# A change to a kernel

A Trainium2 kernel in raw Bass. Each change is traced through the code before it is run; then its result is given, and at the end why.

## The inputs

From the reference program:

~~~python
kernel_name = 'mk_seq_preln_d1_jaxref_r4_6bef95'
~~~

The reference program's inputs, by name, type and shape:

~~~text
L0_attn_x: float32 [16, 512, 256]
L0_attn_Wq: float32 [256, 256]
L0_attn_bq: float32 [256]
L0_attn_Wk: float32 [256, 256]
L0_attn_bk: float32 [256]
L0_attn_Wv: float32 [256, 256]
L0_attn_bv: float32 [256]
L0_attn_Wo: float32 [256, 256]
L0_attn_bo: float32 [256]
L0_attn_J_attn: float32 [16, 16, 16]
L0_attn_lambda_attn: float32 []
L0_ffn_ln_scale: float32 [256]
L0_ffn_ln_bias: float32 [256]
L0_ffn_gate_w: float32 [8, 256]
L0_ffn_Wg: float32 [8, 256, 512]
L0_ffn_Wu: float32 [8, 256, 512]
L0_ffn_Wd: float32 [8, 512, 256]
L0_ffn_sWg: float32 [256, 512]
L0_ffn_sWu: float32 [256, 512]
L0_ffn_sWd: float32 [512, 256]
~~~

## The kernel

This version passes the check below. Parts that the changes do not touch are left out, as marked.

~~~python
import concourse.bass as bass
from concourse import mybir
from contextlib import ExitStack
F32 = mybir.dt.float32
F32R = mybir.dt.float32r
BF16 = mybir.dt.bfloat16
I32 = mybir.dt.int32
ALU = mybir.AluOpType
ACT = mybir.ActivationFunctionType
AX = mybir.AxisListType
P = 128
NB, S, D = 16, 512, 256
H, HD = 16, 16
KT = D // P
TT = S // P
NT = NB * TT
HG = 4
G = H // HG
PG = P // HD
NE, INTER = 8, 512
IT = INTER // P
EPS = 1e-5
MASK = -1e30
NSLOT = 2 * NT + NE - 1
ZR = 3
EARLY = 4
LEAD = 7
STEPS = G * TT
STACK = 3 * 2 * HD
MROW = STACK
LOADS = 16 * 12
PROLOGUE, TAIL = -1, NB
SHARED_FIRST = 9
class Batch:
    def __init__(self, i, off):
        self.i, self.off = i, off
        self.v = off if isinstance(i, int) and i == 0 else i * 2 + off
        self.par = off % 2
        self.fixed = isinstance(i, int)
    def plus(self, k):
        return Batch(self.i, self.off + k)
    def half(self):
        return self.off // 2 if self.fixed else self.i + self.off // 2
    def at_least(self, n):
        return (not self.fixed) or self.off >= n
    def at_most(self, n):
        return (not self.fixed) or self.off <= n
def over_batches(eng, batch):
    batch(Batch(0, PROLOGUE))
    batch(Batch(0, 0))
    with eng.Fori(0, NB // 2 - 2) as i:
        batch(Batch(i, 1))
        batch(Batch(i, 2))
    for last in (NB - 3, NB - 2, NB - 1, TAIL):
        batch(Batch(0, last))
PIECES = [
    (0, 0, "xt", 0, 1), (0, 1, "xt", 1, 1),
    (1, 0, "ot", 3, -1), (1, 1, "mt", 1, 0),
    (2, 0, "k", 0, 1), (2, 1, "k", 1, 1),
    (3, 0, "q", 0, 1), (3, 1, "q", 1, 1),
    (4, 0, "qj", 0, 1), (4, 1, "qj", 1, 1),
    (5, 0, "ot", 0, 0), (5, 1, "mt", 2, 0),
    (6, 1, "v", 0, 1),
    (7, 1, "v", 1, 1),
    (8, 0, "ont", 0, -1),
    (9, 0, "ot", 1, 0), (9, 1, "mt", 3, 0),
    (10, 0, "ont", 1, -1),
    (11, 0, "out", 0, -1),
    (12, 0, "out", 1, -1),
    (13, 0, "ot", 2, 0), (13, 1, "mt", 0, 1),
    (14, 0, "gt", 0, -1), (14, 1, "gt", 1, -1),
    (15, 1, "lg", 0, -1),
]
PER_BATCH = {"xt": 2, "k": 2, "q": 2, "qj": 2, "v": 2, "mt": G, "ot": G, "ont": 2, "out": 2, "gt": 2, "lg": 1}
def piece_exists(b, rel):
    d = b.plus(rel)
    return d.at_least(0) and d.at_most(NB - 1)
def pieces_at(b, n, place):
    found = []
    for at, (step, pl, kind, j, rel) in enumerate(PIECES):
        if step == n and pl == place and piece_exists(b, rel):
            found.append((kind, j, b.plus(rel), piece_before(b, at)))
    return found
def piece_before(b, at):
    for bb, upto in ((b, at), (b.plus(-1), len(PIECES))):
        if bb.fixed and bb.off < PROLOGUE:
            return None
        for _, _, kind, j, rel in reversed(PIECES[:upto]):
            if piece_exists(bb, rel):
                return kind, j, bb.plus(rel)
    return None
def slot(d, g):
    return HG * (2 * d.par + g if g < 2 else 2 + g)
def build(nc, x, wqT, bq, wkT, bk, wvT, bv, woT, bo, J, lam, lns, lnb, gwT, Wg, Wu, Wd, sWg, sWu, sWd, out):
    x_v = x.rearrange("b (t p) d -> b p t d", p=P)
    k_parts = nc.dram_tensor("k_parts", [2, 2, 2, H, HD, S], F32, kind="Internal").ap()
    q_parts = nc.dram_tensor("q_parts", [2, 2, 2, H, HD, S], F32, kind="Internal").ap()
    x1_d = nc.dram_tensor("x1_d", [NB, P, TT, D], F32, kind="Internal").ap()
    ys_d = nc.dram_tensor("ys_d", [NT, P, D], F32, kind="Internal").ap()
    xs_d = nc.dram_tensor("xs_d", [NSLOT * P, D], F32, kind="Internal").ap()
    yo_d = nc.dram_tensor("yo_d", [NSLOT * P, D], F32, kind="Internal").ap()
    top = ExitStack()
    with top:
        def sbt(ctx, name, shape, dt=F32):
            return ctx.enter_context(nc.sbuf_tensor(name, shape, dt))
        ident = sbt(top, "ident", [P, P])
        ones = sbt(top, "ones", [P, P])
        mv2 = sbt(top, "mv2", [P, NT, 2])
        eps = sbt(top, "eps", [P, 1])
        gws = sbt(top, "gws", [P, KT, NE])
        gwb = sbt(top, "gwb", [P, KT, NE])
        logits = sbt(top, "logits", [P, NT, NE])
        xs_zeroed = top.enter_context(nc.semaphore("xs_zeroed"))
        with ExitStack() as c:
            attention_stage(nc, c, sbt, x_v, wqT, bq, wkT, bk, wvT, bv, woT, bo, J, lam,
                            k_parts, q_parts, x1_d, xs_d, ident, ones, mv2, eps, xs_zeroed,
                            lns, lnb, gwT, gws, gwb, logits)
        with ExitStack() as c:
            moe_stages(nc, c, sbt, gws, gwb, logits, Wg, Wu, Wd, sWg, sWu, sWd, out,
                       x1_d, ys_d, xs_d, yo_d, ident, ones, mv2, eps)
def attention_stage(nc, ctx, sbt, x_v, wqT, bq, wkT, bk, wvT, bv, woT, bo, J, lam,
                    k_parts, q_parts, x1_d, xs_d, ident, ones, mv2, eps, xs_zeroed,
                    lns, lnb, gwT, gws, gwb, logits):
    def sb(name, shape, dt=F32):
        return sbt(ctx, name, shape, dt)
    def sem(name):
        return ctx.enter_context(nc.semaphore(name))
    wq = sb("wq", [P, KT, D])
    wk = sb("wk", [P, KT, D])
    wv = sb("wv", [P, KT, D])
    wo = sb("wo", [P, KT, D])
    bq_c = sb("bq_c", [P, 2])
    bk_c = sb("bk_c", [P, 2])
    bv_b = sb("bv_b", [P, D])
    bo_b = sb("bo_b", [P, D])
    lam_b = sb("lam_b", [P, 1])
    jb = sb("jb", [P, 2, P])
    ident_bf = sb("ident_bf", [P, P], BF16)
    mask_bf = sb("mask_bf", [P, P], BF16)
    mv1 = sb("mv1", [P, NT, 2])
    rstd1 = sb("rstd1", [P, NT])
# ... lines 142 to 147 stand in the diff
        bi = sbt(c1, "ln_bi", [P, KT])
        xs1 = sbt(c1, "xs1", [P, EARLY, TT, D])
# ... lines 150 to 155 stand in the diff
        s_st = nc.alloc_semaphore("s_st")
        s_ag = nc.alloc_semaphore("s_ag")
        s_ep = nc.alloc_semaphore("s_ep")
        s_sq = nc.alloc_semaphore("s_sq")
        block = c1.enter_context(nc.Block())
        @block.sync
        def _(sp):
            for r in range(EARLY):
                sp.dma_start(xs1[:, r], x_v[r]).then_inc(s_x[r], 16)
            sp.wait_ge(s_w, 16 * 16)
            sp.nop(nofuse=True)
            sp.wait_ge(s_j, 16 * H)
            sp.nop(nofuse=True)
        @block.scalar
        def _(act):
            for t, src in ((wq, wqT), (wk, wkT), (wv, wvT), (wo, woT)):
                act.dma_start(t[:], src.rearrange("(k p) n -> p k n", p=P)).then_inc(s_w, 16)
            for g in range(2):
                for t, src in ((bq_c, bq), (bk_c, bk)):
                    act.dma_start(t[:, g:g + 1], src[g * P:(g + 1) * P].rearrange("(p o) -> p o", o=1)).then_inc(s_w, 16)
            act.dma_start(bv_b[:], bv.rearrange("(o n) -> o n", o=1).to_broadcast([P, D])).then_inc(s_w, 16)
            act.dma_start(bo_b[:], bo.rearrange("(o n) -> o n", o=1).to_broadcast([P, D])).then_inc(s_w, 16)
            act.dma_start(lam_b[:], lam.rearrange("(o n) -> o n", o=1).to_broadcast([P, 1])).then_inc(s_w, 16)
            act.dma_start(gw[:], gwT.rearrange("(k p) n -> p k n", p=P)).then_inc(s_w, 16)
            for k in range(KT):
                for t, src in ((sc, lns), (bi, lnb)):
                    act.dma_start(t[:, k:k + 1], src[k * P:(k + 1) * P].rearrange("(p o) -> p o", o=1)).then_inc(s_w, 16)
            act.wait_ge(s_jz, 1)
            for h in range(H):
                r = (h % PG) * HD
                act.dma_start(jb[r:r + HD, h // PG, r:r + HD], J[h]).then_inc(s_j, 16)
            act.wait_ge(s_ep, 1)
            act.wait_ge(s_ag, EARLY * TT)
            nc.scalar.activation(rstd1[:, 0:EARLY * TT], mv1[:, 0:EARLY * TT, 1], ACT.Sqrt, bias=eps[:, 0:1]).then_inc(s_sq, 1)
# ... lines 190 to 206 stand in the diff
                nc.gpsimd.tensor_scalar(gwb[:, k], gw[:, k], bi[:, k:k + 1], None, ALU.mult)
            pool.wait_ge(s_j, 16 * H)
            nc.gpsimd.tensor_scalar(jb[:], jb[:], lam_b[:, 0:1], None, ALU.mult).then_inc(s_id, 1)
        @block.vector
        def _(dve):
            nc.vector.memset(eps[:], EPS).then_inc(s_ep, 1)
            for r in range(EARLY):
                dve.wait_ge(s_x[r], 16)
                if r >= 2:
                    dve.wait_ge(s_ag, (r - 1) * TT)
                for t in range(TT):
                    nc.vector.bn_stats(st1[:, r % 2, t], xs1[:, r, t]).then_inc(s_st, 1)
                dve.wait_ge(s_st, (r + 1) * TT)
                for t in range(TT):
                    nc.vector.bn_aggr(mv1[:, r * TT + t], st1[:, r % 2, t]).then_inc(s_ag, 1)
# ... lines 222 to 228 stand in the diff
    th = sb("th", [P, 2, S])
    part = {n: sb("part_" + n, [P, 2, S], F32R) for n in ("kh", "kl", "th", "tl")}
    vt = sb("vt", [P, 2, TT, H, 2 * HD])
    probs = sb("probs", [P, 2, HG, S])
    mx = sb("mx", [P, 2, TT, HG])
    nm = sb("nm", [P, TT, P], F32R)
    mT = sb("mT", [P, S], F32R)
    osb = sb("osb", [P, S])
    rec = sb("rec", [P, TT, HG])
    on = sb("on", [P, 2, TT, D])
    onT = sb("onT", [P, KT, S])
    xres = sb("xres", [P, TT, D])
    st2 = sb("st2", [P, TT, 6])
    mvs = sb("mvs", [P, TT, 2])
    pace = sb("pace", [1, 2])
    ps_rows = [ctx.enter_context(nc.psum_tensor(f"ps_rows{r}", [P, S], F32)) for r in range(2)]
    ps_cols = [ctx.enter_context(nc.psum_tensor(f"ps_cols{r}", [P, 2, S], F32)) for r in range(2)]
    ps_o = ctx.enter_context(nc.psum_tensor("ps_o", [P, S], F32))
    ps_m = ctx.enter_context(nc.psum_tensor("ps_m", [P, S], F32))
    rows_ready = sem("rows_ready")
    max_done = sem("max_done")
    nm_ready = sem("nm_ready")
    nmh_ready = sem("nmh_ready")
    mrow_loaded = sem("mrow_loaded")
    cols_ready = sem("cols_ready")
    exp_done = sem("exp_done")
    sel_done = sem("sel_done")
    pv_done = sem("pv_done")
    o_taken = sem("o_taken")
    ready = {k: sem(k + "_ready") for k in PER_BATCH}
    taken = {k: sem(k + "_taken") for k in PER_BATCH}
    x_loaded = sem("x_loaded")
    xn_ready = sem("xn_ready")
    xres_loaded = sem("xres_loaded")
    xres_ready = sem("xres_ready")
    kth_done = sem("kth_done")
    hi_done = sem("hi_done")
    thi_done = sem("thi_done")
    lo_done = sem("lo_done")
    tlo_done = sem("tlo_done")
    lin_out = [sem(f"lin_out{r}") for r in range(2)]
    tan_out = [sem(f"tan_out{r}") for r in range(2)]
    stack01 = [sem(f"stack01_{r}") for r in range(2)]
    stack23 = [sem(f"stack23_{r}") for r in range(2)]
    rec_ready = sem("rec_ready")
    x1_stored = [sem(f"x1_stored{r}") for r in range(2)]
    st2_ready = sem("st2_ready")
    mvs_ready = sem("mvs_ready")
    const_ready = sem("const_ready")
    ring_loaded = [sem(f"ring_loaded{r}") for r in range(4)]
    st1_ready = sem("st1_ready")
    mv1_ready = sem("mv1_ready")
    root1 = sem("root1")
    rstd1_ready = sem("rstd1_ready")
    ring = [probs[:, r // 2, r % 2 * 2:r % 2 * 2 + 2].rearrange("p h s -> p (h s)").rearrange("p (t d) -> p t d", t=TT)
            for r in range(4)]
    def count(kind, j, b):
        return b.v * PER_BATCH[kind] + j + 1
    def unit(b, n):
        m = n + LEAD
        return b.plus(m // STEPS), (m % STEPS) // TT, m % TT
    block = ctx.enter_context(nc.Block())
    @block.tensor
    def _(pe):
        def piece(b, n, place):
            for kind, j, d, before in pieces_at(b, n, place):
                if before:
                    pe.wait_ge(taken[before[0]], count(*before))
                if kind == "xt":
                    pe.wait_ge(xn_ready, d.v + 1)
                    for t in range(TT):
                        mm = nc.tensor.transpose(ps_m[:, t * P:(t + 1) * P], xn[:, t, j * P:(j + 1) * P], ident[:])
                elif kind in ("k", "q"):
                    pe.wait_ge(taken["xt"], count("xt", 1, d))
                    w = wk if kind == "k" else wq
                    for k in range(KT):
                        mm = nc.tensor.matmul(ps_m[:], w[:, k, j * P:(j + 1) * P], xT[:, k], start=k == 0, stop=k == KT - 1)
                elif kind == "qj":
                    pe.wait_ge(kth_done, d.v * 4 + 3 + j)
                    mm = nc.tensor.matmul(ps_m[:], jb[:, j], th[:, j], start=True, stop=True)
                elif kind == "v":
                    for tt in range(2):
                        t = 2 * j + tt
                        for k in range(KT):
                            mm = nc.tensor.matmul(ps_m[:, tt * D:(tt + 1) * D], xT[:, k, t * P:(t + 1) * P], wv[:, k],
                                                  start=k == 0, stop=k == KT - 1)
                elif kind == "mt":
                    pe.wait_ge(nm_ready, d.v * G + j + 1)
                    for t in range(TT):
                        mm = nc.tensor.transpose(ps_m[:, t * P:(t + 1) * P], nm[:, t].bitcast(F32), ident[:])
                elif kind == "ot":
                    pe.wait_ge(o_taken, d.v * G + j + 1)
                    for t in range(TT):
                        mm = nc.tensor.transpose(ps_m[:, t * P:(t + 1) * P], osb[:, t * P:(t + 1) * P], ident[:])
                elif kind == "ont":
                    pe.wait_ge(taken["ot"], count("ot", G - 1, d))
                    for t in range(TT):
                        mm = nc.tensor.transpose(ps_m[:, t * P:(t + 1) * P], on[:, d.par, t, j * P:(j + 1) * P], ident[:])
                elif kind == "out":
                    pe.wait_ge(taken["ont"], count("ont", 1, d))
                    for tt in range(2):
                        t = 2 * j + tt
                        for k in range(KT):
                            mm = nc.tensor.matmul(ps_m[:, tt * D:(tt + 1) * D], onT[:, k, t * P:(t + 1) * P], wo[:, k],
                                                  start=k == 0, stop=k == KT - 1)
                elif kind == "gt":
                    pe.wait_ge(taken["out"], count("out", 1, d))
                    for t in range(TT):
                        mm = nc.tensor.transpose(ps_m[:, t * P:(t + 1) * P], xres[:, t, j * P:(j + 1) * P], ident[:])
                elif kind == "lg":
                    pe.wait_ge(taken["gt"], count("gt", 1, d))
                    for t in range(TT):
                        for k in range(KT):
                            mm = nc.tensor.matmul(ps_m[:, t * NE:(t + 1) * NE], onT[:, k, t * P:(t + 1) * P], gws[:, k],
                                                  start=k == 0, stop=k == KT - 1)
                mm.then_inc(ready[kind], 1)
        def rows(b, n, h):
            d, g, it = unit(b, n)
            if not (d.at_least(0) and d.at_most(NB - 1)):
                return
            first = d.fixed and d.off == 0 and g == 0 and it == 0 and h < 2
            if g != 1 and it == 0 and h == 0:
                if g == 0:
                    pe.wait_ge(stack01[d.par], (d.half() + 1) * LOADS)
                else:
                    pe.wait_ge(stack23[g - 2], (d.v + 1) * LOADS)
            if not first:
                pe.wait_ge(max_done, d.v * (STEPS * HG) + (g * TT + it) * HG + h - 1)
            hh = slot(d, g) + h
            bank = ps_rows[h % 2]
            nc.tensor.matmul(bank[:, 0:(it + 1) * P], qs[0:STACK, hh, it * P:(it + 1) * P],
                             ks[0:STACK, hh, 0:(it + 1) * P], start=True, stop=False)
            nc.tensor.matmul(bank[:, it * P:(it + 1) * P], ident_bf[:], mask_bf[:], start=False, stop=True)\
                .then_inc(rows_ready, 1)
        def cols(b, n, pair):
            g, jt = n // TT, n % TT
            if pair == 0 and jt == 0:
                pe.wait_ge(mrow_loaded, (b.v * G + g + 1) * 16 * HG)
            if not (b.fixed and b.off == 0 and n == 0):
                pe.wait_ge(exp_done, (b.v * STEPS + n) * 2 + pair - 1)
            for e in range(2):
                hh = slot(b, g) + 2 * pair + e
                mm = nc.tensor.matmul(ps_cols[pair][:, e, jt * P:S], ks[0:MROW + 2, hh, jt * P:(jt + 1) * P],
                                      qs[0:MROW + 2, hh, jt * P:S], start=True, stop=True)
            mm.then_inc(cols_ready, 1)
        def pv(b, n):
            g, jt = n // TT, n % TT
            pe.wait_ge(sel_done, b.v * STEPS + n + 1)
            if n == 0:
                pe.wait_ge(taken["v"], count("v", 1, b))
            if jt == 0 and not (b.fixed and b.off == 0 and g == 0):
                pe.wait_ge(o_taken, b.v * G + g)
            for h in range(HG):
                mm = nc.tensor.matmul(ps_o[2 * HD * h:2 * HD * (h + 1), jt * P:S], vt[:, b.par, jt, g * HG + h],
                                      probs[:, n % 2, h, jt * P:S], start=jt == 0, stop=jt == TT - 1)
            mm.then_inc(pv_done, 1)
# ... lines 385 to 390 stand in the diff
                rows(b, n, 1)
                piece(b, n, 0)
                rows(b, n, 2)
                if att:
                    cols(b, n, 1)
                rows(b, n, 3)
                if n > 0 and att:
                    pv(b, n - 1)
# ... lines 399 to 405 stand in the diff
        def piece(b, n, place):
            for kind, j, d, _ in pieces_at(b, n, place):
                if kind == "xt":
                    act.wait_ge(ready[kind], count(kind, j, d))
                    nc.scalar.activation(xT[:, j], ps_m[:], ACT.Copy).then_inc(taken[kind], 1)
                elif kind in ("k", "q"):
                    c = 0 if kind == "k" else 2
                    act.wait_ge(taken[kind], count(kind, j, d))
                    if kind == "k":
                        if d.at_least(1):
                            act.wait_ge(ready["qj"], d.v * 2 + j - 1)
                    else:
                        act.wait_ge(tlo_done, d.v * 2 + 1 + j)
                    nc.scalar.activation(th[:, j], lin[:, j], ACT.Tanh, scale=1.0 if kind == "k" else 4.0)\
                        .then_inc(kth_done, 1)
                    if kind == "q" or d.at_least(1):
                        act.wait_ge(lin_out[j], (d.v * 2 + c // 2) * 32)
                    nc.scalar.activation(part["kh"][:, j], lin[:, j], ACT.Copy).then_inc(hi_done, 1)
                    if kind == "k":
                        if d.at_least(1):
                            act.wait_ge(tan_out[j], d.v * 64)
                        act.wait_ge(kth_done, d.v * 4 + j + 1)
                        nc.scalar.activation(part["th"][:, j], th[:, j], ACT.Copy).then_inc(thi_done, 1)
                elif kind == "qj":
                    act.wait_ge(ready[kind], count(kind, j, d))
                    act.wait_ge(tan_out[j], d.v * 64 + 32)
                    nc.scalar.activation(part["th"][:, j], ps_m[:], ACT.Copy).then_inc(thi_done, 1)
                elif kind == "mt":
                    act.wait_ge(ready[kind], count(kind, j, d))
                    if j > 0 or d.at_least(1):
                        act.wait_ge(mrow_loaded, (d.v * G + j) * 16 * HG)
                    nc.scalar.activation(mT[0:2 * HG], ps_m[0:2 * HG], ACT.Copy).then_inc(taken[kind], 1)
                elif kind in ("ont", "gt"):
                    act.wait_ge(ready[kind], count(kind, j, d))
                    nc.scalar.activation(onT[:, j], ps_m[:], ACT.Copy).then_inc(taken[kind], 1)
        def exps(b, n, pair):
            g, jt = n // TT, n % TT
            act.wait_ge(cols_ready, (b.v * STEPS + n) * 2 + pair + 1)
            if pair == 0 and not (b.fixed and b.off == 0 and n < 2):
                act.wait_ge(pv_done, b.v * STEPS + n - 1)
            nc.scalar.activation(probs[:, n % 2, 2 * pair:2 * pair + 2, jt * P:S], ps_cols[pair][:, :, jt * P:S],
                                 ACT.Exp).then_inc(exp_done, 1)
        def o_copy(b, g):
            act.wait_ge(pv_done, b.v * STEPS + (g + 1) * TT)
            if g > 0 or b.at_least(1):
                act.wait_ge(ready["ot"], b.v * G + g)
            nc.scalar.activation(osb[:], ps_o[:], ACT.Copy).then_inc(o_taken, 1)
        def batch(b):
            att = b.at_least(0) and b.at_most(NB - 1)
            for n in range(STEPS):
                if b.fixed and b.off == PROLOGUE and n == 14:
                    act.wait_ge(mv1_ready, NB - EARLY)
                    nc.scalar.activation(rstd1[:, EARLY * TT:], mv1[:, EARLY * TT:, 1], ACT.Sqrt, bias=eps[:, 0:1]).then_inc(root1, 1)
                if att:
                    exps(b, n, 0)
                piece(b, n, 0)
                if att:
                    exps(b, n, 1)
                if n % TT == 0:
                    if n > 0 and att:
                        o_copy(b, n // TT - 1)
                    if n == 0 and b.at_least(1):
                        o_copy(b.plus(-1), G - 1)
                piece(b, n, 1)
        over_batches(act, batch)
    @block.vector
    def _(dve):
        def layer_norm(d):
            dve.wait_ge(x_loaded, (d.v + 1) * 16)
            for t in range(TT):
                if d.fixed:
                    m, r = mv1[:, d.off * TT + t, 0:1], rstd1[:, d.off * TT + t:d.off * TT + t + 1]
                else:
                    m = mv1[:, bass.ds(d.v * TT + t, 1), 0]
                    r = rstd1[:, bass.ds(d.v * TT + t, 1)]
                ts = nc.vector.tensor_scalar(xn[:, t], xn[:, t], m, r, ALU.subtract, ALU.mult)
            ts.then_inc(xn_ready, 1)
        def maximum(b, n, h):
            d, g, it = unit(b, n)
            if not (d.at_least(0) and d.at_most(NB - 1)):
                return
            gb = g % 2
            dve.wait_ge(rows_ready, d.v * (STEPS * HG) + (g * TT + it) * HG + h + 1)
            nc.vector.tensor_reduce(mx[:, gb, it, h:h + 1], ps_rows[h % 2][:, 0:(it + 1) * P], AX.X, ALU.max)\
                .then_inc(max_done, 1)
            if it == TT - 1 and h == HG - 1:
                dve.wait_ge(max_done, d.v * (STEPS * HG) + (g + 1) * TT * HG)
                if g > 0 or d.at_least(1):
                    dve.wait_ge(ready["mt"], d.v * G + g)
                pair = nm[:, :, 0:2 * HG].rearrange("p t (h two) -> p t h two", two=2)
# ... lines 496 to 500 left out
        def piece(b, n, place):
            for kind, j, d, _ in pieces_at(b, n, place):
                if kind in ("xt", "mt", "ont", "gt"):
# ... lines 504 to 513 left out
                elif kind == "qj":
# ... lines 515 to 525 left out
                elif kind == "ot":
                    pso = ps_m[:].rearrange("p (t h e) -> p t h e", t=TT, h=HG)
                    nc.vector.reciprocal(rec[:], pso[:, :, :, HD]).then_inc(rec_ready, 1)
                    dve.wait_ge(rec_ready, d.v * G + j + 1)
                    nc.vector.tensor_tensor(
                        on[:, d.par, :, j * HG * HD:(j + 1) * HG * HD].rearrange("p t (h e) -> p t h e", h=HG),
                        pso[:, :, :, 0:HD], rec[:].unsqueeze(3).to_broadcast([P, TT, HG, HD]), ALU.mult)\
                        .then_inc(taken[kind], 1)
                elif kind == "lg":
                    at = d.v * TT
                    nc.vector.tensor_copy(logits[:, at:at + TT] if d.fixed else logits[:, bass.ds(at, TT)],
# ... lines 537 to 540 left out
                    nc.vector.tensor_tensor(x1, ps_m[:].rearrange("p (t e) -> p t e", t=2), x1, ALU.add)\
                        .then_inc(taken[kind], 1)
        def statistics(d, t):
            if t == 0 or t == 2:
                dve.wait_ge(taken["out"], count("out", t // 2, d))
            nc.vector.bn_stats(st2[:, t], xres[:, t]).then_inc(st2_ready, 1)
            if t == TT - 1:
                dve.wait_ge(st2_ready, (d.v + 1) * TT)
                nc.vector.tensor_copy(pace_v[:], eps[0:1])
                for k in range(TT):
                    s_ = nc.vector.bn_aggr(mvs[:, k], st2[:, k])
                s_.then_inc(mvs_ready, 1)
                dve.wait_ge(mvs_ready, d.v + 1)
                at = d.v * TT
                nc.vector.tensor_copy(mv2[:, at:at + TT] if d.fixed else mv2[:, bass.ds(at, TT)], mvs[:])
        def statistics1(k):
            dve.wait_ge(ring_loaded[k % 4], (k // 4 + 1) * 16)
            if k >= 2:
                dve.wait_ge(mv1_ready, k - 1)
            for t in range(TT):
                nc.vector.bn_stats(st1[:, k % 2, t], ring[k % 4][:, t]).then_inc(st1_ready, 1)
            dve.wait_ge(st1_ready, (k + 1) * TT)
            for t in range(TT):
                a = nc.vector.bn_aggr(mv1[:, (EARLY + k) * TT + t], st1[:, k % 2, t])
            a.then_inc(mv1_ready, 1)
        def batch(b):
            for n in range(STEPS):
                if b.fixed and b.off == PROLOGUE and n < NB - EARLY:
                    statistics1(n)
                if b.fixed and b.off == 0 and n == 0:
                    dve.wait_ge(root1, 1)
                    nc.vector.reciprocal(rstd1[:, EARLY * TT:], rstd1[:, EARLY * TT:]).then_inc(rstd1_ready, 1)
                    dve.wait_ge(rstd1_ready, 1)
                maximum(b, n, 0)
                maximum(b, n, 1)
                piece(b, n, 0)
                maximum(b, n, 2)
                maximum(b, n, 3)
                piece(b, n, 1)
                if 11 <= n < 11 + TT and piece_exists(b, -1):
                    statistics(b.plus(-1), n - 11)
                if n == 9 and b.plus(2).at_most(NB - 1):
                    layer_norm(b.plus(2))
        layer_norm(Batch(0, 0))
        nc.vector.memset(nm[:].bitcast(F32), 0.0).then_inc(const_ready, 1)
        nc.vector.memset(vt[:, :, :, :, HD:2 * HD], 1.0).then_inc(const_ready, 1)
        over_batches(dve, batch)
    @block.gpsimd
    def _(pool):
        def piece(b, n, place):
            for kind, j, d, _ in pieces_at(b, n, place):
                if kind in ("k", "q"):
                    c = 0 if kind == "k" else 2
                    pool.wait_ge(hi_done, d.v * 4 + c + j + 1)
                    if kind == "q" or d.at_least(1):
                        pool.wait_ge(lin_out[j], (d.v * 2 + c // 2) * 32)
                    nc.gpsimd.tensor_tensor(part["kl"][:, j], lin[:, j], part["kh"][:, j].bitcast(F32), ALU.subtract)\
                        .then_inc(lo_done, 1)
                    if kind == "k":
                        pool.wait_ge(thi_done, d.v * 4 + j + 1)
                        if d.at_least(1):
                            pool.wait_ge(tan_out[j], d.v * 64)
                        nc.gpsimd.tensor_tensor(part["tl"][:, j], th[:, j], part["th"][:, j].bitcast(F32), ALU.subtract)\
                            .then_inc(tlo_done, 1)
        def select(b, n):
            jt = n % TT
            pool.wait_ge(exp_done, (b.v * STEPS + n) * 2 + 2)
            nc.gpsimd.tensor_tensor(pace[:, n % 2:n % 2 + 1], eps[0:1], eps[0:1], ALU.add)
            blk = probs[:, n % 2, :, jt * P:(jt + 1) * P]
            nc.gpsimd.affine_select(out=blk, in_=blk, compare_op=ALU.is_ge, fill=0.0, base=0,
                                    pattern=[[0, HG], [1, P]], channel_multiplier=-1).then_inc(sel_done, 1)
        def batch(b):
            att = b.at_least(0) and b.at_most(NB - 1)
            for n in range(STEPS):
                piece(b, n, 0)
                if att:
                    select(b, n)
                piece(b, n, 1)
                if n == 6 and piece_exists(b, -1):
                    d = b.plus(-1)
# ... lines 621 to 627 stand in the diff
        assert NSLOT == (NB - 1) * ZR * ZR
        xs_z = xs_d.rearrange("(a p s) d -> a p (s d)", p=P, s=ZR)
        def store(d, kind, j, row, done, tile, out_sem):
            dram = k_parts if kind == "k" else q_parts
            sp.wait_ge(*done)
            sp.nop(nofuse=True)
            sp.dma_start(dram[d.par, row[0], row[1], j * PG:(j + 1) * PG].rearrange("h r t -> (h r) t"), part[tile][:, j].bitcast(F32))\
                .then_inc(out_sem[j], 16)
        def store_parts(d, kind, j):
            if kind == "k" and j == 0 and d.at_least(2):
                sp.wait_ge(stack23[1], (d.v - 1) * LOADS)
                sp.nop(nofuse=True)
            if kind in ("k", "q"):
                n = d.v * 4 + (0 if kind == "k" else 2) + j + 1
                store(d, kind, j, (0, 0), (hi_done, n), "kh", lin_out)
                store(d, kind, j, (1, 0), (lo_done, n), "kl", lin_out)
            if kind in ("k", "qj"):
                n = d.v * 4 + (0 if kind == "k" else 2) + j + 1
                store(d, kind, j, (0, 1), (thi_done, n), "th", tan_out)
                store(d, kind, j, (1, 1), (tlo_done, d.v * 2 + j + 1) if kind == "k" else (taken["qj"], count("qj", j, d)),
                      "tl", tan_out)
        def load_stack(d, g, groups, stack, dram, pair, done, sides=(0, 1)):
            for a, part_no in enumerate(pair):
                for c in sides:
                    r = (2 * a + c) * HD
                    sp.dma_start(stack[r:r + HD, slot(d, g):slot(d, g) + HG * groups].bitcast(F32),
                                 dram[d.par, part_no, c, HG * g:HG * (g + groups)].rearrange("h r t -> r h t"))\
                        .then_inc(done, 16)
        KEY_PARTS, QUERY_PARTS = (0, 1, 0), (0, 0, 1)
        def load_keys01(d):
            for j in range(2):
                sp.wait_ge(lin_out[j], d.v * 64 + 32)
                sp.nop(nofuse=True)
                sp.wait_ge(tan_out[j], d.v * 64 + 32)
                sp.nop(nofuse=True)
            if d.at_least(2):
                sp.wait_ge(cols_ready, (d.v - 1) * STEPS * 2)
                sp.nop(nofuse=True)
            load_stack(d, 0, 2, ks, k_parts, KEY_PARTS, stack01[d.par])
        def load_queries01(d, side):
            for j in range(2):
                sp.wait_ge((lin_out, tan_out)[side][j], (d.v + 1) * 64)
                sp.nop(nofuse=True)
            load_stack(d, 0, 2, qs, q_parts, QUERY_PARTS, stack01[d.par], (side,))
        def load_group(d, g):
            if d.at_least(1):
                sp.wait_ge(cols_ready, ((d.v - 1) * STEPS + (g + 1) * TT) * 2)
                sp.nop(nofuse=True)
            load_stack(d, g, 1, ks, k_parts, KEY_PARTS, stack23[g - 2])
            load_stack(d, g, 1, qs, q_parts, QUERY_PARTS, stack23[g - 2])
        def max_rows(d, g):
            sp.wait_ge(taken["mt"], d.v * G + g + 1)
            sp.nop(nofuse=True)
            for h in range(HG):
                sp.dma_start(qs[MROW:MROW + 2, slot(d, g) + h].bitcast(F32), mT[2 * h:2 * h + 2, :].bitcast(F32)).then_inc(mrow_loaded, 16)
        def x_of(view, d):
            return view[d.off] if d.fixed else view[bass.ds(d.v, 1)].rearrange("o p t e -> (o p) t e")
        def batch(b):
            for n in range(STEPS):
                if b.fixed and b.off == PROLOGUE and n < NB - EARLY - 4:
                    sp.wait_ge(st1_ready, (n + 1) * TT)
                    sp.dma_start(ring[n % 4], x_v[EARLY + 4 + n]).then_inc(ring_loaded[n % 4], 16)
                if n == 3 and b.plus(2).at_most(NB - 1):
                    sp.wait_ge(ready["xt"], (b.v + 2) * 2)
                    sp.nop(nofuse=True)
                    sp.dma_start(xn[:], x_of(x_v, b.plus(2))).then_inc(x_loaded, 16)
                if n == 0 and b.at_least(0) and b.at_most(NB - 1):
                    load_group(b, 3)
                for place in range(2):
                    for kind, j, d, _ in pieces_at(b, n, place):
                        if kind in ("k", "q", "qj"):
                            store_parts(d, kind, j)
                            if (kind, j) == ("q", 1):
                                load_keys01(d)
                            if (kind, j) == ("qj", 1):
                                load_queries01(d, 0)
                                load_queries01(d, 1)
                        elif kind == "mt":
                            max_rows(d, j)
                        elif kind == "out":
# ... lines 708 to 712 left out
                if n in (9, 10, 11) and b.at_least(0) and b.at_most(NB - 2):
                    at = b.v * ZR + n - 9
                    dest = xs_z[at] if b.fixed else xs_z[bass.ds(at, 1)].rearrange("o p n -> (o p) n")
                    sp.dma_start(dest, zrows[:]).then_inc(xs_zeroed, 16)
# ... lines 717 to 752 left out
class SharedExpert:
    def __init__(self, nc, ctx, sbt, tag, base, count, weights, x1_d, ys_d, ident, mv2, rstd2):
        def sb(name, shape, dt=F32):
            return sbt(ctx, name + tag, shape, dt)
        def sem(name):
            return ctx.enter_context(nc.semaphore(name + tag))
        self.nc, self.base, self.count, self.weights = nc, base, count, weights
# ... lines 760 to 766 left out
        self.x2T = sb("x2T", [P, 2, 2, KT, S], F32R)
        self.sg = sb("sg", [P, 2, S])
        self.h = sb("h", [P, 2, S])
        self.hT = sb("hT", [P, 2, 2, IT, S], F32R)
        self.ysb = sb("ysb", [P, 2, 2, 2, D])
        self.xin = sb("xin", [P, TT, D])
        self.ps_t = [ctx.enter_context(nc.psum_tensor(f"ps_t{r}" + tag, [P, S], F32)) for r in range(2)]
        self.ps_g = [ctx.enter_context(nc.psum_tensor(f"ps_g{r}" + tag, [P, S], F32)) for r in range(2)]
        self.ps_u = [ctx.enter_context(nc.psum_tensor(f"ps_u{r}" + tag, [P, S], F32)) for r in range(2)]
# ... lines 776 to 796 left out
    def batch_of(self, view, s):
        return view[self.base + s.off] if s.fixed else view[bass.ds(s.v + self.base, 1)].rearrange("o p t d -> (o p) t d")
# ... lines 799 to 906 left out
    def norm(self, dve, s):
# ... lines 908 to 912 left out
        for t in range(TT):
            at = (s.v + self.base) * TT + t
            if s.fixed:
# ... lines 916 to 967 left out
def route_stage(nc, ctx, sbt, x1_d, xall, ones, mv2, eps, rstd2, logits, gws, gwb, pos, wgt, slot_e):
    def sb(name, shape, dt=F32):
        return sbt(ctx, name, shape, dt)
    def sem(name):
        return nc.alloc_semaphore(name)
# ... lines 973 to 989 left out
    base = sb("base", [P, NE])
# ... lines 991 to 1088 left out
        then(nc.vector.scalar_tensor_tensor(out=b[:], in0=oh[0][:], scalar=-2.0, in1=prob[:], op0=ALU.mult, op1=ALU.add))
# ... lines 1090 to 1120 left out
def scatter_stage(nc, ctx, sbt, shared_weights, x1_d, xall, ys_d, xs_d, ident, mv2, rstd2, pos):
# ... lines 1122 to 1161 left out
    def _(dve):
# ... lines 1163 to 1166 left out
        def norm_tile(s, c):
            at = s.v * 2 * TT + c
            k = slice(at, at + 1) if s.fixed else bass.ds(at, 1)
            tile = xall[:, at] if s.fixed else xall[:, k].rearrange("p o e -> p (o e)")
            mean = mv2[:, at, 0:1] if s.fixed else mv2[:, k, 0]
            if s.at_least(1) or c >= RING:
                dve.wait_ge(scattered[c % RING], (s.v * 2 * TT // RING + c // RING if s.fixed else s.v * (2 * TT // RING) + c // RING) * 32)
# ... lines 1174 to 1208 left out
def expert_stage(nc, ctx, sbt, Wg, Wu, Wd, xs_d, yo_d, ident, slot_e):
    def sb(name, shape, dt=F32):
        return sbt(ctx, name, shape, dt)
# ... lines 1212 to 1266 left out
    def rows_of(view, s):
        return view[s.off] if s.fixed else view[bass.ds(s.v, 1)].rearrange("o p d -> (o p) d")
# ... lines 1269 to 1303 left out
    def _(pe):
        def expert(s):
            at = slot_e[0:1, s.off:s.off + 1] if s.fixed else slot_e[0:1, bass.ds(s.v, 1)]
# ... lines 1307 to 1426 left out
def combine_stage(nc, ctx, sbt, shared_weights, x1_d, yo_d, ys_d, out, ident, mv2, rstd2, pos, wgt):
# ... lines 1428 to 1444 left out
    def round_of(view, s):
        return view[s.off] if s.fixed else view[bass.ds(s.v, 1)].rearrange("o p t d -> (o p) t d")
# ... lines 1447 to 1449 left out
    def _(sp):
        def load_acc(s):
            if s.at_least(2):
                sp.wait_ge(stored[s.par], s.half() * 16)
                sp.nop(nofuse=True)
                last = s.fixed and s.off == ROUNDS - 1
                for r in range(2):
                    stored_r = (NB - BASE + 1 - r) // 2 if last else s.half() - (1 if r > s.par else 0)
                    if last or not s.fixed or stored_r > 0:
# ... lines 1459 to 1469 left out
        def step(s):
# ... lines 1471 to 1477 left out
            if s.fixed and s.off == ROUNDS - 1:
# ... lines 1479 to 1496 left out
    def _(pool):
        def stage(s, c):
# ... lines 1499 to 1503 left out
            src = pos[:, at] if s.fixed else pos[:, bass.ds(at, 1)].rearrange("p o r -> p (o r)")
# ... lines 1505 to 1510 left out
        def step(s):
            for c in range(2 * TT):
                stage(s, c)
                if not (s.fixed and s.off == 0 and c == 0):
# ... lines 1515 to 1519 left out
    def _(dve):
        def add_tile(s, c):
            dve.wait_ge(gathered[c], s.v * 32 + 32)
            at = s.v * (2 * TT) + c
            k = slice(at, at + 1) if s.fixed else bass.ds(at, 1)
# ... lines 1525 to 1541 left out
def kernel(**inputs):
# ... lines 1543 to 1561 left out
    args.append(nc.dram_tensor("out_0_dram", (NB, S, D), F32, kind="ExternalOutput").ap())
# ... lines 1563 to 1565 left out
~~~

## The check

Each version is built for the chip and then run in the instruction-level simulator with its race detector on. The run must end, and the outputs must be finite and agree with the reference within bounds. A version can fail by a data race, a semaphore race, a deadlock, NaN or inf, wrong values, a read of memory that it has not written, or a refusal by the build. The simulator fills memory that was never written with NaN and refuses most reads of bytes that still belong to an earlier tile.

## Change 1, to the kernel above

~~~diff
--- before.py
+++ after.py
@@ -142,6 +142,7 @@
     st1 = sb("st1", [P, 2, TT, 6])
     zrows = sb("zrows", [P, ZR * D])
     pace_v = sb("pace_v", [1, 1])
+    ks = sb("ks", [P, 6 * HG, S], F32R)
     with nc.cleanup_on_exit(), ExitStack() as c1:
         gw = sbt(c1, "gw", [P, KT, NE])
         sc = sbt(c1, "ln_sc", [P, KT])
@@ -150,6 +151,7 @@
         s_w = nc.alloc_semaphore("s_w")
         s_j = nc.alloc_semaphore("s_j")
         s_x = [nc.alloc_semaphore(f"s_x{r}") for r in range(EARLY)]
+        s_kz = nc.alloc_semaphore("s_kz")
         s_jz = nc.alloc_semaphore("s_jz")
         s_id0 = nc.alloc_semaphore("s_id0")
         s_id = nc.alloc_semaphore("s_id")
@@ -190,17 +192,21 @@
         @block.gpsimd
         def _(pool):
             nc.gpsimd.memset(jb[:], 0.0).then_inc(s_jz, 1)
-            nc.gpsimd.memset(zrows[:], 0.0)
+            nc.gpsimd.memset(zrows[:], 0.0).then_inc(s_id0, 1)
             nc.gpsimd.memset(ident[:], 0.0).then_inc(s_id0, 1)
             nc.gpsimd.memset(ident_bf[:], 0.0).then_inc(s_id0, 1)
             nc.gpsimd.memset(mask_bf[:], 0.0).then_inc(s_id0, 1)
             nc.gpsimd.memset(ones[:], 1.0).then_inc(s_id0, 1)
-            pool.wait_ge(s_id0, 4)
+            pool.wait_ge(s_id0, 5)
             for t in (ident, ident_bf):
                 nc.gpsimd.affine_select(out=t[:], in_=t[:], compare_op=ALU.not_equal, fill=1.0, base=0,
                                         pattern=[[-1, P]], channel_multiplier=1).then_inc(s_id, 1)
             nc.gpsimd.affine_select(out=mask_bf[:], in_=mask_bf[:], compare_op=ALU.is_ge, fill=MASK, base=0,
                                     pattern=[[-1, P]], channel_multiplier=1).then_inc(s_id, 1)
+            pool.wait_ge(s_id, 3)
+            pool.wait_ge(s_jz, 1)
+            nc.gpsimd.memset(ks[MROW:P].bitcast(F32), 1.0).then_inc(s_kz, 1)
+            pool.wait_ge(s_kz, 1)
             pool.wait_ge(s_w, 16 * 16)
             for k in range(KT):
                 nc.gpsimd.tensor_scalar(gws[:, k], gw[:, k], sc[:, k:k + 1], None, ALU.mult)
@@ -222,7 +228,6 @@
             dve.wait_ge(s_sq, 1)
             nc.vector.reciprocal(rstd1[:, 0:EARLY * TT], rstd1[:, 0:EARLY * TT])
     qs = sb("qs", [P, 6 * HG, S], F32R)
-    ks = sb("ks", [P, 6 * HG, S], F32R)
     xn = sb("xn", [P, TT, D])
     xT = sb("xT", [P, KT, S])
     lin = sb("lin", [P, 2, S])
@@ -385,6 +390,8 @@
         def batch(b):
             att = b.at_least(0) and b.at_most(NB - 1)
             for n in range(STEPS):
+                if b.fixed and b.off == PROLOGUE and n == 8:
+                    pe.wait_ge(const_ready, 2)
                 rows(b, n, 0)
                 if att:
                     cols(b, n, 0)
@@ -399,7 +406,6 @@
                 if n == 0 and b.at_least(1):
                     pv(b.plus(-1), STEPS - 1)
                 piece(b, n, 1)
-        pe.wait_ge(const_ready, 3)
         over_batches(pe, batch)
     @block.scalar
     def _(act):
@@ -621,7 +627,6 @@
                     pool.wait_ge(xres_loaded, (d.v + 1) * 16)
                     nc.gpsimd.tensor_tensor(xres[:], xres[:], bo_b[:].unsqueeze(1).to_broadcast([P, TT, D]), ALU.add)\
                         .then_inc(xres_ready, 1)
-        nc.gpsimd.memset(ks[MROW:P].bitcast(F32), 1.0).then_inc(const_ready, 1)
         over_batches(pool, batch)
     @block.sync
     def _(sp):
~~~

### Trace

1. Hunks in order.
 - `ks` `[P, 24, 512]` F32R (48 KiB per partition) is now allocated before the `c1` scope.
 - New semaphore `s_kz` in the setup scope.
 - Pool setup: the `zrows` memset now increments `s_id0`, and that wait goes 4 to 5. New waits are `s_id` 3 and `s_jz` 1. The memset `ks[MROW:P]` increments `s_kz`, followed by a wait on `s_kz`.
 - The old allocation of `ks` after `qs` goes.
 - PE: a wait `const_ready` 2 at PROLOGUE, n == 8.
 - PE: `pe.wait_ge(const_ready, 3)` before `over_batches` goes.
 - Pool: the old `ks` memset with its `const_ready` increment goes.

2. Space. `ks` stays live to the end of `attention_stage`, as before, so the total in the second block is a permutation of the old one. In the setup scope, `xs1` takes 4*4*256*4 = 16384 bytes, with `gw`, `sc` and `bi` adding under 100. Setup therefore holds the earlier buffers + 48 KiB + about 16 KiB. After setup the same base carries `ks` + `qs` (96 KiB) + `xn`, `xT`, `lin`, `th` and more. The setup peak is below the later one, so no new limit is approached.

3. Aliasing. Does anything in `c1` share bytes with `ks`? `ks` is entered on `ctx` before `c1` opens, so `c1` buffers lie outside it. After `c1` closes, `qs` (48 KiB) is the next allocation and covers the old `xs1` bytes, as it did before. The ones written in setup are under the same handle `ks` that PE reads later. No later allocation can take those bytes, because `ctx` still owns them.

4. `s_id0`. Increments are `zrows`, `ident`, `ident_bf`, `mask_bf`, `ones`: five. The wait is 5. With the `zrows` increment counted and the wait left at 4, `ones` could have been missing; the number moved with it. `affine_select` on `ident` then follows its memset's completion, which matters because consecutive Pool instructions do not order different cores (the Trainium skill, GPSIMD Engine Reference). Closed by `pool.wait_ge(s_id0, 5)`.

5. `s_id`. Before the new wait there are two selects in the loop over `(ident, ident_bf)` and one on `mask_bf`: 3. The fourth increment is the `jb` scaling, issued after the wait on the same queue. Could it meet the wait for 3 in place of a select? No, it is issued only once the wait has passed. `s_jz` receives one increment and is read with `>= 1` by ACT and now Pool; neither consumes it.

6. The memset itself. MROW = 3*2*16 = 96, so it writes partitions 96 to 127 and 24*512 fp32 words, in SBUF, on Pool. It is the same instruction and operand as the removed one, so dtype and start partition are legal in the same way. `s_kz` reaches 1 and Pool waits on that before continuing; the wait has exactly one producer, just ahead of it. Deadlock? The `s_id` and `s_jz` producers are all earlier on Pool and depend on nothing later. ACT's `J` loads wait on `s_jz`, raised by Pool's first memset, so `s_j` still completes and Pool's later `s_w` and `s_j` waits are met.

7. Who reads `ks` rows 96 and up? `rows` reads `ks[0:STACK]`, partitions 0 to 95 only. `cols` reads `ks[0:MROW + 2]`, partitions 0 to 97, so rows 96 and 97 need the ones. The first `cols` is at batch 0, n = 0. The SP stack loads write rows `r:r + HD` with r at most 80, so up to 95: disjoint from the memset, and nothing overwrites the ones in later batches. `mrow_loaded` DMAs go into `qs`, not `ks`.

8. What orders the memset before PE, now that `const_ready` no longer carries it? Pool waited on `s_kz` inside the first `nc.Block`, and PE reads in a second Block. Does the end of a block order engines? The printed program depends on it elsewhere: `nc.cleanup_on_exit()` retires setup semaphores that other engines waited on. SP's closing waits for `s_w` and `s_j` with nops also only make sense if the block end publishes them. The code of the block exit is not printed.

9. Did the old PE wait carry anything else? It placed PE behind Pool's setup as well as DVE's constants. PE's early reads in PROLOGUE are:
 - n = 0, `xt`: `xn` and `ident`, with `pe.wait_ge(xn_ready, d.v + 1)` = 1 for `xn`; `ident` from setup.
 - n = 2 and 3: `wk` and `wq`, loaded under `s_w`, which SP and Pool wait to 256 (16 transfers: 4+4+3+1+4).
 - n = 4: `jb`, scaled as Pool's last setup instruction; its `s_id` increment is waited on by nobody printed. In the old code a Pool memset followed it, but a Pool instruction's completion does not prove the previous one's on every core, so the ordering already rested on the block boundary.
 - n = 6 and 7: `wv`.
 All are setup data and use the same boundary as step 8.

10. `const_ready` now. Increments: DVE's memset of `nm` and of `vt[..., HD:2 * HD]`, total 2. PE waits for 2, so both must have landed. First uses: `mt` j = 0 is piece (13, 1, "mt", 0, 1), at PROLOGUE n = 13, reading `nm`. `pv` first runs in batch 0 at n = 1, reading the ones of `vt`. Both are later than n = 8. Before n = 8 only `xt`, `k`, `q`, `qj` and `v` run on PE, and none reads `nm` or `vt`. `rows` starts at n = 9, because m = n + 7 must reach 16.

11. Can the n = 8 wait be missed or hang? `over_batches` calls `Batch(0, PROLOGUE)` once, with `fixed` true, so it is emitted once, outside the `Fori`. DVE issues both memsets before `over_batches`, right after `layer_norm(Batch(0, 0))`, which needs only `x_loaded` 1, the first load of x; that initial load stands in omitted lines and is not touched. No cycle through PE. The remaining waits in a middle batch (i = 3, say) are unaltered.

12. PE now may run its first `xt` transposes before the `vt` memset ends. They write `ps_m`; DVE's memsets touch SBUF only. The chain `taken[...]` still guards `ps_m` reuse. Pool starting its prologue sooner also matters little: its first `k` piece waits on `hi_done`.

13. Weighing. The riskiest new access is PE's read of `ks` rows 96 and 97 in `cols`. It is closed by `pool.wait_ge(s_kz, 1)` in the setup block and the block boundary that other setup data already need. The moved `const_ready` wait precedes the first reader, at n = 13, and its count matches two increments. The expected result is a clean run; the residual doubt is the unseen block exit.

Verdict before the run: it passes the check (chance of passing: 92 in 100).

### Result

The version passed the check.

## Why change 1 passed

A near version failed with a data race:

~~~text
RaceCondition: Serialization hazard (Pool instruction with Q7 core 6 writing SBUF partitions 96-111 then Pool instruction with Q7 core 0 writing SBUF partitions 96-111): the earlier instruction is Pool instruction #14 and engine Pool is only synchronized with Pool instructions through #10 when the current instruction issues; two Q7 cores both reading, or both writing, the same 16 SBUF partitions at the same time can corrupt data and hang the Pool engine (seen on trn2 hardware). Make the Pool engine wait for the earlier instruction's completion before it issues the current one.
Earlier instruction:
[cut]
~~~

From that version to this one:

~~~diff
--- before.py
+++ after.py
@@ -59,7 +59,7 @@
     (2, 0, "k", 0, 1), (2, 1, "k", 1, 1),
     (3, 0, "q", 0, 1), (3, 1, "q", 1, 1),
-    (4, 1, "qj", 0, 1),
-    (5, 0, "ot", 0, 0), (5, 1, "qj", 1, 1),
-    (6, 0, "mt", 2, 0), (6, 1, "v", 0, 1),
+    (4, 0, "qj", 0, 1), (4, 1, "qj", 1, 1),
+    (5, 0, "ot", 0, 0), (5, 1, "mt", 2, 0),
+    (6, 1, "v", 0, 1),
     (7, 1, "v", 1, 1),
     (8, 0, "ont", 0, -1),
@@ -152,4 +152,5 @@
         s_j = nc.alloc_semaphore("s_j")
         s_x = [nc.alloc_semaphore(f"s_x{r}") for r in range(EARLY)]
+        s_kz = nc.alloc_semaphore("s_kz")
         s_jz = nc.alloc_semaphore("s_jz")
         s_id0 = nc.alloc_semaphore("s_id0")
@@ -192,10 +193,10 @@
         def _(pool):
             nc.gpsimd.memset(jb[:], 0.0).then_inc(s_jz, 1)
-            nc.gpsimd.memset(zrows[:], 0.0)
+            nc.gpsimd.memset(zrows[:], 0.0).then_inc(s_id0, 1)
             nc.gpsimd.memset(ident[:], 0.0).then_inc(s_id0, 1)
             nc.gpsimd.memset(ident_bf[:], 0.0).then_inc(s_id0, 1)
             nc.gpsimd.memset(mask_bf[:], 0.0).then_inc(s_id0, 1)
             nc.gpsimd.memset(ones[:], 1.0).then_inc(s_id0, 1)
-            pool.wait_ge(s_id0, 4)
+            pool.wait_ge(s_id0, 5)
             for t in (ident, ident_bf):
                 nc.gpsimd.affine_select(out=t[:], in_=t[:], compare_op=ALU.not_equal, fill=1.0, base=0,
@@ -203,5 +204,8 @@
             nc.gpsimd.affine_select(out=mask_bf[:], in_=mask_bf[:], compare_op=ALU.is_ge, fill=MASK, base=0,
                                     pattern=[[-1, P]], channel_multiplier=1).then_inc(s_id, 1)
-            nc.gpsimd.memset(ks[MROW:P].bitcast(F32), 1.0)
+            pool.wait_ge(s_id, 3)
+            pool.wait_ge(s_jz, 1)
+            nc.gpsimd.memset(ks[MROW:P].bitcast(F32), 1.0).then_inc(s_kz, 1)
+            pool.wait_ge(s_kz, 1)
             pool.wait_ge(s_w, 16 * 16)
             for k in range(KT):
~~~

The riskiest access is `nc.gpsimd.memset(ks[MROW:P].bitcast(F32), 1.0)`. Its operand starts at partition 96, so Q7 core 0 serves partitions 96-111. The 128-partition Pool instructions beside it have core 6 there. Program order does not hold one core back for another.

The deciding rule comes from the message: two cores writing the same 16 partitions need the earlier Pool instruction complete before the later one issues.

In the near version the memset followed the `mask_bf` select with no wait. The earlier instruction, #14, is likely that select. Synchronization only through #10 fits `pool.wait_ge(s_id0, 4)`, with `ones` likely #10.

Here `pool.wait_ge(s_id, 3)` covers the selects. `pool.wait_ge(s_id0, 5)` with the new `zrows` increment, and `pool.wait_ge(s_jz, 1)`, cover the earlier memsets. After it, `pool.wait_ge(s_kz, 1)` holds back the `gws` operations, which start at partition 0. Dropping each wait singly: not run.

In the kernel before the change, the memset opened the second block, behind the block boundary. Afterwards `pe.wait_ge(const_ready, 3)` ordered it ahead of the PE and ACT work that leads to Pool's first `hi_done` wait.

On a chip. No chip run of this version is shown, and a pass in the simulator leaves that open.

The trace in hindsight. The forecast was right. No step named the real risk. Step 6 came nearest: it quoted the `s_kz` wait, but checked only legality and deadlock, not that core 0 serves partition 96 in this memset while core 6 serves it in its neighbours. Step 4 used the Pool ordering rule for `ident` alone, where it gives no reason: that memset and that select both start at partition 0, so the same core serves the same partitions in both.

Step 9 is wrong that a Pool instruction's completion does not prove the previous one's on every core. The Trainium skill (GPSIMD Engine Reference) says that an instruction completes when all eight cores are done, and that a core starts the next instruction after finishing its share of the last. So in the old code `pe.wait_ge(const_ready, 3)` also covered the `jb` scaling.

Step 11 is false in "needs only `x_loaded` 1": `dve.wait_ge(x_loaded, (d.v + 1) * 16)` gives 16 at `d.v` = 0.

Steps 8 and 9 rested on the unprinted block exit, and step 11 on an omitted first load. The pass settles for the simulator that the setup data, `ks` included, are ordered before the second block's readers and that the n = 8 wait is met.

To carry over. When a Pool instruction whose operand starts at a nonzero partition is moved among full-width Pool instructions, map cores from each operand's start and check for a completion wait on both sides of it.
